# A change to a kernel

A Trainium2 kernel in raw Bass. Each change is traced through the code before it is run; then its result is given, and at the end why.

## The inputs

From the reference program:

~~~python
kernel_name = 'mk_conv_attn_hybrid_d2_conv_nhwc512_r2_f02397'
~~~

The reference program's inputs, by name, type and shape:

~~~text
x: float32 [8, 56, 56, 256]
L0_conv_W_u: float32 [512, 256]
L0_conv_b_u: float32 [512]
L0_conv_W_v: float32 [512, 256]
L0_conv_b_v: float32 [512]
L0_conv_W_o: float32 [256, 512]
L0_conv_b_o: float32 [256]
L0_conv_rpe_in_w: float32 [256, 2]
L0_conv_rpe_in_b: float32 [256]
L0_conv_rpe_h_w: float32 [3, 256, 256]
L0_conv_rpe_h_b: float32 [3, 256]
L0_conv_rpe_out_w: float32 [512, 256]
L0_conv_rpe_out_b: float32 [512]
L1_attn_W_qkv: float32 [768, 256]
L1_attn_W_proj: float32 [256, 256]
L1_attn_b_proj: float32 [256]
L1_ffn_fc1_w: float32 [1024, 256]
L1_ffn_fc1_b: float32 [1024]
L1_ffn_fc2_w: float32 [128, 1024]
L1_ffn_fc2_b: float32 [128]
~~~

## The kernel

This version passes the check below. Parts that the changes do not touch are left out, as marked.

~~~python
from contextlib import ExitStack
import numpy as np
import concourse.bass as bass
from concourse import mybir
F32 = mybir.dt.float32
F32R = mybir.dt.float32r
ACT = mybir.ActivationFunctionType
ALU = mybir.AluOpType
AX = mybir.AxisListType
BATCH, SIDE, CH = 8, 56, 256
TOKENS = SIDE * SIDE
WIDE = 512
TAPS = 2 * SIDE - 1
POINTS = TAPS
FREQ = SIDE
ROWS = 2 * FREQ
TAPS_PAD = 112
HALVES = CH // 128
CHUNK_ROWS = 8
CHUNK = CHUNK_ROWS * SIDE
CHUNKS = TOKENS // CHUNK
# ... lines 22 to 28 stand in the diff
V_SCALE = float((HEAD ** -0.5) * CH // 8)
RMS_EPS = 1e-08
GN_EPS = 1e-05
ATT_EPS = 1e-06
LN_EPS = 1e-05
def angles(a, b):
    return 2.0 * np.pi * ((np.outer(a, b) % POINTS) / POINTS)
def shape_constants():
    pos, freq, full = np.arange(SIDE), np.arange(FREQ), np.arange(POINTS)
    tap = np.arange(TAPS) - (SIDE - 1)
    c = {}
    w = angles(pos, freq)
    row = np.concatenate([np.cos(w), -np.sin(w)], 1)
# ... lines 42 to 60 left out
    c["same_head"] = np.kron(np.eye(128 // HEAD), np.ones((HEAD, HEAD)))
    heads = np.kron(np.eye(128 // HEAD), np.ones((1, HEAD)))
    row_head = np.zeros((128, 32))
    row_head[:, :CHUNKS * 4] = np.tile(heads, (CHUNKS, 1)).T
    c["row_head"] = row_head
    spread = np.zeros((4, 32, CHUNKS, 128))
    for j in range(CHUNKS):
        spread[:, 4 * j:4 * j + 4, j] = heads
    c["spread"] = spread.reshape(128, CHUNKS, 128)
    z_rows = np.zeros((4, 32, HALVES, 128))
# ... lines 71 to 78 stand in the diff
    lo = np.clip(np.floor(at).astype(np.int32), 0, CH // 2 - 2)
    frac = at - lo.astype(np.float32)
    interp = np.zeros((CH, CH // 2), np.float32)
    interp[np.arange(CH), lo] += np.float32(1.0) - frac
    interp[np.arange(CH), lo + 1] += frac
    c["interp"] = interp.reshape(HALVES, 128, 128).transpose(1, 0, 2)
    return {k: np.ascontiguousarray(v, dtype=np.float32) for k, v in c.items()}
def rows_of_chunk(rows, g):
    return rows.rearrange("k b i c -> k (b i) c")[:, bass.ds(g * CHUNK_ROWS, CHUNK_ROWS), :]
def product(nc, out, weights, data, start, stop):
    passes = [(0, 0), (0, 1), (1, 0)]
    for i, (a, b) in enumerate(passes):
        last = nc.tensor.matmul(out, weights[a], data[b], start=start and i == 0, stop=stop and i == len(passes) - 1)
    return last
class Tools:
# ... lines 94 to 99 left out
            self.phase.close()
            self.nc.clear_and_free_semaphores(self.semaphores)
            self.nc.all_engine_barrier()
    def sb(self, name, shape, dtype=F32):
        return self.phase.enter_context(self.nc.sbuf_tensor(f"{self.tag}_{name}", shape, dtype))
    def ps(self, name, shape):
        return self.phase.enter_context(self.nc.psum_tensor(f"{self.tag}_{name}_ps", shape, F32))
    def sem(self, name):
        self.semaphores.append(self.nc.alloc_semaphore(name=f"{self.tag}_{name}"))
# ... lines 109 to 153 stand in the diff
                        sp.dma_start(d["kern_rows"][:, bass.ds((s * 2 + u) * RPE_ROWS, RPE_ROWS), :],
# ... lines 155 to 164 stand in the diff
                        pe.wait_ge(squared, s * PER + n + 1)
# ... lines 166 to 192 stand in the diff
                        pe.wait_ge(row_out, s * TAIL + max(m - 1, 0))
                        nc.tensor.matmul(row_ps[m % 2][:ROWS, :], row_taps[:], coef[m % 2][:],
                                         start=True, stop=True).then_inc(row_mm, 1)
# ... lines 196 to 239 stand in the diff
                        act.wait_ge(row_mm, s * TAIL + m + 1)
                        if r == 0:
                            act.wait_ge(stored[u], s * 16)
# ... lines 243 to 298 stand in the diff
        raw_taps = T.sb("raw_taps", [TAPS, 3, POINTS])
        parts = ("high", "low")
        col_fwd = [T.sb(f"col_fwd_{part}", [2 * SIDE, 2, POINTS], F32R) for part in parts]
        col_taps = [T.sb(f"col_taps_{part}", [TAPS, 3, POINTS], F32R) for part in parts]
        col_inv = T.sb("col_inv", [POINTS, 2, 2 * SIDE])
        taps_in = T.sb("taps_in", [TAPS, 2, WIDE])
        taps = [T.sb(f"taps_{part}", [TAPS, 2, WIDE], F32R) for part in parts]
        v_in = T.sb("v_in", [2 * SIDE, BATCH, WIDE])
        v = [T.sb(f"v_{part}", [2 * SIDE, BATCH, WIDE], F32R) for part in parts]
# ... lines 308 to 316 left out
        (consts_in, high_consts, low_consts, taps_loaded, high_taps, low_taps, high_v, low_v, taps_mm, spec_ready, fwd_mm,
         multiplied, combined, inv_mm, y_ready) = (T.sem(n) for n in names)
        PAIRS = BATCH // 2
        LAG = 2
        v_loaded = [T.sem(f"v_loaded{i}") for i in range(PAIRS)]
        y_stored = [T.sem(f"y_stored{i}") for i in range(PAIRS)]
        HIGH_AHEAD, LOW_AHEAD = 3, 2
        LOOP = (FREQ - 2) // 2
        loads = [(raw_fwd, "col_fwd"), (raw_taps, "col_taps"), (col_inv, "col_inv")]
        splits = [(raw_fwd, col_fwd), (raw_taps, col_taps)]
        SLOTS = 2
        def buffer_free(eng, sem, n):
            eng.wait_ge(sem, n + 1)
        def done(eng, sem, n):
            eng.wait_ge(sem, SLOTS + n + 1)
# ... lines 332 to 339 left out
        def load_taps(eng, k, ahead):
            for part in range(2):
                eng.dma_start(taps_in[:, part, :], d["kern_rows"][ahead + FREQ * part:, 0:TAPS, :][k]).then_inc(taps_loaded, 16)
# ... lines 343 to 347 left out
        def store_y(eng, k, pair):
            for part in range(2):
                eng.dma_start(d["y_rows"][2 * k + part, 2 * pair:2 * pair + 2, :, :].rearrange("b i c -> i b c"),
                              y_out[part * SIDE:(part + 1) * SIDE, 2 * pair:2 * pair + 2, :]).then_inc(y_stored[pair], 16)
        with nc.Block() as block:
# ... lines 353 to 382 left out
            def _(pe):
                pe.wait_ge(consts_in, 16 * len(loads))
                pe.wait_ge(low_consts, len(splits))
# ... lines 386 to 427 left out
            def _(act):
                def split_v(k, pair):
                    act.wait_ge(v_loaded[pair], k * 32 + 32)
                    images = slice(2 * pair, 2 * pair + 2)
                    nc.scalar.activation(v[0][:, images, :], v_in[:, images, :], ACT.Copy).then_inc(high_v, 1)
                def split_taps(k):
                    act.wait_ge(taps_loaded, k * 32 + 32)
                    nc.scalar.activation(taps[0][:], taps_in[:], ACT.Copy).then_inc(high_taps, 1)
# ... lines 436 to 440 left out
                def step(k, i, more, more2):
                    for b in range(BATCH):
# ... lines 443 to 452 left out
                        nc.scalar.activation(y_out[:, b, :], y_ps[b % 2][:2 * SIDE, :], ACT.Copy).then_inc(y_ready, 1)
                act.sem_inc(y_ready, SLOTS)
                act.wait_ge(consts_in, 16 * len(loads))
                for raw, split in splits:
                    nc.scalar.activation(split[0][:], raw[:], ACT.Copy).then_inc(high_consts, 1)
# ... lines 458 to 466 left out
            def _(dve):
                def split_v(k, pair):
                    dve.wait_ge(high_v, k * PAIRS + pair + 1)
                    images = slice(2 * pair, 2 * pair + 2)
                    nc.vector.tensor_tensor(v[1][:, images, :], v_in[:, images, :], v[0][:, images, :].bitcast(F32),
                                            ALU.subtract).then_inc(low_v, 1)
                def split_taps(k):
                    dve.wait_ge(high_taps, k + 1)
                    nc.vector.tensor_tensor(taps[1][:], taps_in[:], taps[0][:].bitcast(F32), ALU.subtract).then_inc(low_taps, 1)
                dve.sem_inc(multiplied, SLOTS)
                for i, (raw, split) in enumerate(splits):
                    dve.wait_ge(high_consts, i + 1)
                    nc.vector.tensor_tensor(split[1][:], raw[:], split[0][:].bitcast(F32), ALU.subtract).then_inc(low_consts, 1)
# ... lines 480 to 482 left out
                def step(k, i, more, more2):
                    dve.wait_ge(spec_ready, k + 1)
                    for b in range(BATCH):
# ... lines 486 to 488 left out
                        nc.vector.tensor_tensor(cross[b % 2][:], v_ps[b % 2][:POINTS, :], spec[i][:, WIDE:],
                                                ALU.mult).then_inc(multiplied, 1)
# ... lines 491 to 500 left out
            def _(pool):
                pool.sem_inc(combined, SLOTS)
                def step(k, i, more, more2):
                    for b in range(BATCH):
                        done(pool, multiplied, k * BATCH + b)
                        buffer_free(pool, inv_mm, k * BATCH + b)
                        nc.gpsimd.tensor_tensor(prod[b % 2][:, :WIDE], direct[b % 2][:, :WIDE], direct[b % 2][:, WIDE:], ALU.subtract)
                        nc.gpsimd.tensor_tensor(prod[b % 2][:, WIDE:], cross[b % 2][:, :WIDE], cross[b % 2][:, WIDE:],
                                                ALU.add).then_inc(combined, 1)
                with pool.Fori(0, LOOP) as s:
                    for i in range(2):
                        step(s * 2 + i, i, True, True)
                last_steps(step)
def stats_phase(nc, d):
    with Tools(nc, "st") as T:
        ident, group_mean = T.sb("ident", [128, 128]), T.sb("group_mean", [128, 128])
# ... lines 517 to 520 left out
        var, root, scale, shift = (T.sb(n, [128, HALVES]) for n in ("var", "root", "scale", "shift"))
# ... lines 522 to 524 left out
        consts_in, transposed, measured, chain, group_mm, rooted, row_mm, rows_made, rows_stored = (
            T.sem(n) for n in ("consts_in", "transposed", "measured", "chain", "group_mm", "rooted", "row_mm",
                               "rows_made", "rows_stored"))
# ... lines 528 to 535 left out
        with nc.Block() as block:
            @block.sync
            def _(sp):
                sp.dma_start(ident[:], d["ident"]).then_inc(consts_in, 16)
                sp.dma_start(group_mean[:], d["group_mean"]).then_inc(consts_in, 16)
                for j in range(CHUNKS):
                    sp.dma_start(x_in[j][:], d["x_tiles"][j]).then_inc(x_loaded[j], 16)
                with sp.Fori(1, BATCH) as b:
                    for j in range(CHUNKS):
                        sp.wait_ge(transposed, (b - 1) * CHUNKS + j + 1)
                        sp.dma_start(x_in[j][:], d["x_tiles"][b * CHUNKS + j]).then_inc(x_loaded[j], 16)
            @block.tensor
            def _(pe):
                pe.wait_ge(consts_in, 32)
                def group_means(b, step):
# ... lines 551 to 557 left out
                    elif step == 5:
                        pe.wait_ge(chain, b * LINKS + 8)
                        for i, col in enumerate((scale, shift)):
                            for h in range(HALVES):
                                at = (i * HALVES + h) * 128
# ... lines 563 to 581 left out
            def _(act):
                with act.Fori(0, BATCH) as b:
                    act.wait_ge(chain, b * LINKS + 5)
                    nc.scalar.activation(root[:], var[:], ACT.Sqrt).then_inc(rooted, 1)
                    act.wait_ge(rows_made, b + 1)
                    for j in range(CHUNKS):
                        act.dma_start(d["gn_rows"][b * CHUNKS + j], rows[0:1, :]).then_inc(rows_stored, 16)
                act.wait_ge(rows_stored, 16 * BATCH * CHUNKS)
# ... lines 590 to 632 left out
def project_phase(nc, d):
    with Tools(nc, "pr") as T:
# ... lines 635 to 640 left out
        ident = T.sb("ident", [128, 128])
# ... lines 642 to 646 left out
        ssum, root, guarded, inv = (T.sb(n, [TILE, 2 * TILES]) for n in ("ssum", "root", "guarded", "inv"))
# ... lines 648 to 664 left out
        loads = [(raw_v, "w_v"), (raw_fwd, "row_fwd"), (v_bias, "v_bias"), (ident, "ident")]
# ... lines 666 to 682 left out
        with nc.Block() as block:
# ... lines 684 to 719 left out
            def _(pool):
# ... lines 721 to 728 left out
                def scale(s, u, first=False):
# ... lines 730 to 793 left out
            def _(act):
# ... lines 795 to 805 left out
                def roots(s):
                    act.wait_ge(squared, 2 * s + 2)
                    act.wait_ge(eps_added, s)
                    nc.scalar.activation(root[:], ssum[:], ACT.Sqrt, scale=1.0 / CH).then_inc(rooted, 1)
# ... lines 810 to 861 left out
            def _(dve):
# ... lines 863 to 870 left out
                def low_xn(s, u):
# ... lines 872 to 874 left out
                    high, low = xn_parts[u]
                    nc.vector.tensor_tensor(low[:], xn_t[u][:], high[:].bitcast(F32), ALU.subtract).then_inc(low_x, 1)
                def bias(chunk, t):
# ... lines 878 to 881 left out
                def low_part(chunk, t):
                    dve.wait_ge(high_v, number(chunk) * TILES + t + 1)
                    high, low = v_parts[t]
# ... lines 885 to 919 left out
def mix_phase(nc, d):
    with Tools(nc, "mx") as T:
# ... lines 922 to 927 left out
        ident = T.sb("ident", [128, 128])
# ... lines 929 to 941 left out
        var, root, inv, shift = ([T.sb(f"{n}{u}", [TILE, TILES]) for u in range(2)] for n in ("var", "root", "inv", "shift"))
        n1 = [T.sb(f"n1{u}", [TILE, TILES, CH]) for u in range(2)]
        n1_t = [T.sb(f"n1_t{u}", [128, HALVES, CHUNK]) for u in range(2)]
        BLOCKS = WIDE // 128
# ... lines 946 to 960 left out
        loads = [(u_bias, "u_bias"), (o_bias, "o_bias"), (row_inv, "row_inv"), (ident, "ident")]
# ... lines 962 to 970 left out
        with nc.Block() as block:
            @block.sync
            def _(sp):
                for tile, name in loads:
                    sp.dma_start(tile[:], d[name]).then_inc(consts_in, 16)
                sp.dma_start(raw_u, d["w_u"]).then_inc(consts_in, 16)
                sp.dma_start(raw_o, d["w_o"]).then_inc(consts_in, 16)
                with sp.Fori(0, PAIRS) as s:
                    for u in range(2):
                        g = s * 2 + u
                        sp.wait_ge(low_x, s * 2)
                        sp.dma_start(xn_in[u][:], d["xn_t"][g]).then_inc(xn_loaded[u], 16)
                        sp.wait_ge(resid_ready, s * 2)
                        sp.dma_start(x_in[u][:], d["x_tiles"][g]).then_inc(x_loaded[u], 16)
                        sp.dma_start(gn[u][:].rearrange("p a c -> p (a c)"), d["gn_rows"][g].to_broadcast([TILE, 2 * CH])
                                     ).then_inc(x_loaded[u], 16)
                        sp.wait_ge(y_mm, s * 2 * BLOCKS)
                        sp.dma_start(y_in[u][:], rows_of_chunk(d["y_rows"], g)).then_inc(y_loaded[u], 16)
            @block.gpsimd
            def _(pool):
                pool.wait_ge(consts_in, 16 * (len(loads) + 2))
                with pool.Fori(0, PAIRS) as s:
                    for u in range(2):
                        g = s * 2 + u
                        pool.wait_ge(x_loaded[u], s * 32 + 32)
                        pool.wait_ge(t1_ready, s * 2 * 2)
                        nc.gpsimd.tensor_tensor(shift1[u][:], gn[u][:, 1, :], o_bias[:], ALU.add)
                        nc.gpsimd.tensor_scalar(scale1[u][:], gn[u][:, 0, :], 1.0, 1.0, ALU.mult, ALU.add).then_inc(row_prep, 1)
                        pool.wait_ge(row_prep, g + 1)
                        nc.gpsimd.tensor_tensor(resid[u][:], x_in[u][:], scale1[u][:].unsqueeze(1).to_broadcast([TILE, TILES, CH]),
                                                ALU.mult).then_inc(scaled_x, 1)
                        pool.wait_ge(scaled_x, g + 1)
                        nc.gpsimd.tensor_tensor(resid[u][:], resid[u][:], shift1[u][:].unsqueeze(1).to_broadcast([TILE, TILES, CH]),
                                                ALU.add).then_inc(resid_ready, 1)
# ... lines 1005 to 1062 left out
            def _(act):
# ... lines 1064 to 1077 left out
                def gates(s, u, blocks):
                    g = 2 * s + u
                    for c in blocks:
# ... lines 1081 to 1083 left out
                        nc.scalar.activation(gate[u][:, c, :], u_ps[c % 2][:, :CHUNK], ACT.Silu,
                                             bias=u_bias[:, c:c + 1]).then_inc(gate_ready, 1)
# ... lines 1086 to 1095 left out
                def roots(s, u):
                    g = 2 * s + u
                    act.wait_ge(var_ready, g + 1)
                    nc.scalar.activation(root[u][:], var[u][:], ACT.Sqrt).then_inc(rooted, 1)
                    act.wait_ge(t1_ready, 2 * g + 2)
                    act.dma_start(d["t1_tiles"][g], t1[u][:]).then_inc(t1_stored[u], 16)
# ... lines 1102 to 1205 left out
def attention_phase(nc, d):
    with Tools(nc, "at") as T:
        NT = CHUNKS * TILES
        HB = 128 // HEAD
        BLOCKS = 4
        GROUP = 32
        COMPACT = BLOCKS * GROUP
        AHEAD = (CHUNKS - 1) * HB
        w_qkv = [T.sb(f"w_qkv_{part}", [128, HALVES, 3 * CH], F32R) for part in ("high", "low")]
        w_proj = T.sb("w_proj", [128, HALVES, CH])
        p_bias = T.sb("p_bias", [TILE, CH])
        ident = T.sb("ident", [128, 128])
# ... lines 1218 to 1222 left out
        n_t = [[T.sb(f"n_t{i}_{part}", [128, HALVES, CHUNK], F32R) for part in ("high", "low")] for i in range(2)]
        qk_t = T.sb("qk_t", [128, BLOCKS, TOKENS])
        k_v = T.sb("k_v", [TILE, NT, 2 * CH])
        part, part2 = (T.sb(n, [128, BLOCKS, CHUNKS]) for n in ("part", "part2"))
# ... lines 1227 to 1232 left out
        rows = [T.sb(f"rows_{part}", [COMPACT, CHUNK], F32R) for part in ("high", "low")]
# ... lines 1234 to 1242 left out
        bank = [T.ps(f"bank{i}", [128, 512]) for i in range(8)]
# ... lines 1244 to 1264 left out
        loads = [(w_proj, "w_proj"), (p_bias, "p_bias"), (ident, "ident"), (same_head, "same_head"),
# ... lines 1266 to 1269 left out
        def window(x, j):
            at = AHEAD - j * HB
# ... lines 1272 to 1284 left out
        with nc.Block() as block:
# ... lines 1286 to 1320 left out
            def _(pool):
                nc.gpsimd.memset(sel[:], 0.0).then_inc(cleared, 1)
                pool.wait_ge(consts_in, 16 * len(loads))
                def image(b, more):
                    for j in range(CHUNKS):
                        pool.wait_ge(t1_loaded[j % 2], (b * PER_SLOT[j % 2] + j // 2 + 1) * 16)
                        nc.gpsimd.tensor_tensor(t1[j % 2][:], t1[j % 2][:], p_bias[:].unsqueeze(1).to_broadcast([TILE, TILES, CH]),
                                                ALU.add).then_inc(t1_biased, 1)
                over_images(pool, image)
            @block.tensor
            def _(pe):
                pe.wait_ge(consts_in, 16 * len(loads))
                pe.wait_ge(split_consts, 3)
                def image(b, more):
# ... lines 1335 to 1424 left out
                    def update(j):
                        if j >= 2:
                            pe.wait_ge(upd_ready, b * UPDS + HALVES * (j - 1))
                        at = j % 2 * HALVES
# ... lines 1429 to 1503 left out
            def _(dve):
# ... lines 1505 to 1509 left out
                def low_part(b, i):
                    dve.wait_ge(high_ready, b * 2 * CHUNKS + i + 1)
                    high, low = n_t[i % 2]
# ... lines 1513 to 1640 left out
def ffn_phase(nc, d):
    with Tools(nc, "ff") as T:
# ... lines 1643 to 1653 left out
        NT = CHUNKS * TILES
        moments = T.sb("moments", [TILE, BATCH, NT, 2])
        var, root = T.sb("var", [TILE, BATCH, NT]), T.sb("root", [TILE, BATCH, NT])
# ... lines 1657 to 1671 left out
            T.sem(n) for n in ("consts_in", "fc1_mm", "fc1_ready", "var_ready", "rooted", "inverted",
                               "shift_ready", "norm_ready", "n2_ready", "base_ready", "sums_ready", "low_mm", "low_ready",
                               "hid_mm", "hid_ready", "new_mm", "change_ready", "up_mm", "out_ready"))
        loaded, stored = ([T.sem(f"{n}{u}") for u in range(2)] for n in ("loaded", "stored"))
        PAIRS = BATCH * CHUNKS // 2
        loads = [(fc1_raw, "fc1"), (interp, "interp"), (fc1_bias, "fc1_bias"), (fc2, "fc2"), (fc2_bias, "fc2_bias"),
# ... lines 1678 to 1689 left out
        with nc.Block() as block:
            @block.sync
            def _(sp):
                for tile, name in loads:
                    sp.dma_start(tile[:], d[name]).then_inc(consts_in, 16)
                for b in range(BATCH):
                    sp.dma_start(moments[:, b], d["t2_moments"][b]).then_inc(consts_in, 16)
                for u in range(2):
                    sp.dma_start(t2[u][:], d["t2_tiles"][u]).then_inc(loaded[u], 16)
                def store(s, u):
                    sp.wait_ge(out_ready, 2 * (2 * s + u + 1))
                    sp.dma_start(d["out"][2 * s + u], out[u][:]).then_inc(stored[u], 16)
                with sp.Fori(0, PAIRS - 1) as s:
                    for u in range(2):
                        sp.wait_ge(base_ready, s * 2 + u + 1)
                        sp.wait_ge(n2_ready, s * 2 + u + 1)
                        sp.dma_start(t2[u][:], d["t2_tiles"][(s + 1) * 2 + u]).then_inc(loaded[u], 16)
                    for u in range(2):
                        store(s, u)
                for u in range(2):
                    store(PAIRS - 1, u)
                for u in range(2):
                    sp.wait_ge(stored[u], 16 * PAIRS)
            @block.gpsimd
            def _(pool):
                def add(s, u):
                    pool.wait_ge(n2_ready, s * 2 + u + 1)
                    nc.gpsimd.tensor_tensor(base[u][:], t2[u][:], n2[u][:], ALU.add).then_inc(base_ready, 1)
                add(0, 0)
                add(0, 1)
                with pool.Fori(0, PAIRS - 1) as s:
                    for u in range(2):
                        pool.wait_ge(out_ready, 2 * (2 * s + u + 1))
                        add(s + 1, u)
            @block.tensor
            def _(pe):
# ... lines 1726 to 1734 left out
                def first_hidden(s, u):
                    pe.wait_ge(low_ready, 2 * s + u + 1)
                    for m in range(FB):
                        hidden(s, u, m)
                def low_band(s, u):
                    g = 2 * s + u
                    pe.wait_ge(sums_ready, g + 1)
                    pe.wait_ge(low_ready, g)
# ... lines 1743 to 1778 left out
            def _(act):
                act.wait_ge(consts_in, 16 * ALL_LOADS)
                for i in range(2):
                    act.wait_ge(fc1_mm, i + 1)
                    nc.scalar.activation(fc1[:, i * 512:(i + 1) * 512], up_ps[i][:], ACT.Copy).then_inc(fc1_ready, 1)
                act.wait_ge(var_ready, 1)
                nc.scalar.activation(root[:], var[:], ACT.Sqrt).then_inc(rooted, 1)
                def take_low(s, u):
                    act.wait_ge(low_mm, 2 * s + u + 1)
                    buffer_used(act, change_ready, s, u)
                    nc.scalar.activation(low[u][:], low_ps[:, :PAIRS_T], ACT.Copy).then_inc(low_ready, 1)
                def front(s, u):
                    take_low(s, u)
                def step(now, after):
# ... lines 1793 to 1795 left out
                    for m in range(NB):
                        act.wait_ge(hid_mm, g * NB + m + 1)
                        nc.scalar.activation(hid[:, m, :], hid_ps[m % FB][:, :PAIRS_T], ACT.Gelu,
                                             bias=fc1_bias[:, m:m + 1]).then_inc(hid_ready, 1)
# ... lines 1800 to 1803 left out
            def _(dve):
                dve.wait_ge(consts_in, 16 * ALL_LOADS)
                nc.vector.tensor_scalar(var[:], moments[:, :, :, 1], LN_EPS, None, ALU.add).then_inc(var_ready, 1)
                dve.wait_ge(rooted, 1)
                flat = "p b n -> p (b n)"
                nc.vector.reciprocal(norms[:, :, 0], root[:].rearrange(flat)).then_inc(inverted, 1)
                dve.wait_ge(inverted, 1)
                nc.vector.scalar_tensor_tensor(out=norms[:, :, 1], in0=moments[:, :, :, 0].rearrange(flat), scalar=-1.0,
                                               in1=norms[:, :, 0], op0=ALU.mult, op1=ALU.mult).then_inc(shift_ready, 1)
                dve.wait_ge(shift_ready, 1)
                def normalise(s, u):
                    g = 2 * s + u
                    buffer_used(dve, n2_ready, s, u)
                    nc.vector.tensor_copy(norm[u][:], norms[:, bass.ds(g * TILES, TILES), :]).then_inc(norm_ready, 1)
# ... lines 1818 to 1829 left out
                def step(now, after):
# ... lines 1831 to 1843 left out
                    for pair in range(TILES // 2):
                        dve.wait_ge(up_mm, 2 * g + pair + 1)
                        nc.vector.tensor_tensor(out[u][:, 2 * pair:2 * pair + 2, :],
                                                up_ps[pair][:TILE, :].rearrange("p (t c) -> p t c", t=2),
                                                base[u][:, 2 * pair:2 * pair + 2, :], ALU.add).then_inc(out_ready, 1)
# ... lines 1849 to 1864 left out
    d["out"] = d["result"].rearrange(flat).rearrange("(g t p) c -> g p t c", t=TILES, p=TILE)
    for phase in (kernel_rows_phase, stats_phase, project_phase, columns_phase, mix_phase, attention_phase, ffn_phase):
        phase(nc, d)
def kernel(**inputs):
    import concourse.bacc as bacc
    from concourse.bass_utils import run_bass_kernel_spmd
    a = {k: np.asarray(v) for k, v in inputs.items()}
    def on_partitions(w):
        return w.reshape(-1, 128, *w.shape[1:]).swapaxes(0, 1)
# ... lines 1874 to 1888 stand in the diff
        "fc1": on_partitions(a[ffn + "fc1_w"].T), "fc1_bias": a[ffn + "fc1_b"].reshape(-1, 128).T,
        "fc2": on_partitions(a[ffn + "fc2_w"].T), "fc2_bias": a[ffn + "fc2_b"][:, None],
        **shape_constants(),
    }
    arrays = {k: np.ascontiguousarray(v) for k, v in arrays.items()}
    nc = bacc.Bacc("TRN2", target_bir_lowering=False, num_devices=1)
    d = {k: nc.dram_tensor(k, v.shape, mybir.dt.from_np(v.dtype), kind="ExternalInput").ap() for k, v in arrays.items()}
    d["result"] = nc.dram_tensor("result", (BATCH, SIDE, SIDE, CH), F32, kind="ExternalOutput").ap()
    program(nc, d)
    return run_bass_kernel_spmd(nc, [arrays], core_ids=[0]).results[0]["result"]
~~~

## The check

Each version is built for the chip and then run in the instruction-level simulator with its race detector on. The run must end, and the outputs must be finite and agree with the reference within bounds. A version can fail by a data race, a semaphore race, a deadlock, NaN or inf, wrong values, a read of memory that it has not written, or a refusal by the build. The simulator fills memory that was never written with NaN and refuses most reads of bytes that still belong to an earlier tile. The race detector takes semaphore waits and drains, with what follows from them, as order. Queue order serves between TensorE's matmuls and transposes, except in the row-tile case below; on another engine it does not order a compute instruction's write after an earlier compute instruction's read, whatever the distance. It also counts as data races, when nothing orders them, two engines on one PSUM bank and 32-partition quadrant, reads included; two matmuls from different row tiles of one tiling mode into one bank and quadrant; and two Pool instructions in which different Q7 cores both read or both write the same 16 partitions, the cores being counted from each operand's start partition. A wait on an engine's compute instruction covers its earlier compute instructions. Most reads of SBUF or PSUM bytes last written under another tensor's name are refused, padding included.

## Change 1, to the kernel above

~~~diff
--- before.py
+++ after.py
@@ -22,7 +22,7 @@
 TILE = 2 * SIDE
 TILES = CHUNK // TILE
 RPE_ROWS = 4
-RPE_CHUNK = RPE_ROWS * TAPS
+RPE_CHUNK = RPE_ROWS * TAPS_PAD
 RPE_LAYERS = 3
 HEAD = 32
 HIDDEN = 1024
@@ -71,8 +71,12 @@
     for h in range(HALVES):
         z_rows[2 + h, :CHUNKS * 4, h] = np.tile(heads, (CHUNKS, 1))
     c["z_rows"] = z_rows.reshape(128, HALVES, 128)
-    p, q = np.meshgrid(np.arange(TAPS_PAD) - (SIDE - 1), tap, indexing="ij")
-    c["coords"] = np.stack([p.ravel(), q.ravel()], 0)
+    reach = np.arange(TAPS_PAD) - (SIDE - 1)
+    p, q = (x.ravel() for x in np.meshgrid(reach, reach, indexing="ij"))
+    c["coords"] = np.stack([p, p, q, q, np.ones_like(p), np.ones_like(p)], 0)
+    row = np.arange(128)
+    c["low_rows"] = -np.stack([row % 2 == 1, row % 32 == 2, row % 32 == 1], 1).astype(np.float32)
+    c["own_row"] = (row[:, None] // 32 == np.arange(RPE_ROWS)).astype(np.float32)
     c["pair_up"] = np.kron(np.eye(CH // 2), np.ones((1, 2))) * 0.5
     c["pair_tok"] = np.kron(np.eye(SIDE), np.ones((2, 1))) * 0.5
     at = np.linspace(0.0, 1.0, CH, dtype=np.float32) * np.float32(CH // 2 - 1)
@@ -109,45 +113,57 @@
         return self.semaphores[-1]
 def kernel_rows_phase(nc, d):
     with Tools(nc, "kr") as T:
-        w_in = T.sb("w_in", [2, CH])
+        raw_in = T.sb("raw_in", [6, CH])
         raw_h = T.sb("raw_h", [128, RPE_LAYERS, HALVES, CH])
         raw_out = T.sb("raw_out", [128, HALVES, WIDE])
+        raw_bias = T.sb("raw_bias", [128, RPE_LAYERS, CH])
+        w_in = [T.sb(f"w_in_{part}", [6, CH], F32R) for part in ("high", "both")]
         w_h = [T.sb(f"w_h_{part}", [128, RPE_LAYERS, HALVES, CH], F32R) for part in ("high", "low")]
         w_out = [T.sb(f"w_out_{part}", [128, HALVES, WIDE], F32R) for part in ("high", "low")]
-        bias = T.sb("bias", [128, RPE_LAYERS + 1, HALVES])
+        bias_rows = [T.sb(f"bias_rows_{part}", [128, RPE_LAYERS, CH], F32R) for part in ("high", "both")]
         out_bias = T.sb("out_bias", [TAPS, WIDE])
         row_taps = T.sb("row_taps", [TAPS, ROWS])
         mean_ch = T.sb("mean_ch", [128, 128])
-        one = T.sb("one", [1, 1])
-        coords = T.sb("coords", [2, TAPS_PAD * TAPS])
-        t = [T.sb(f"t{u}", [128, HALVES, RPE_CHUNK]) for u in range(2)]
+        ident = T.sb("ident", [128, 128])
+        low_rows = T.sb("low_rows", [128, 3])
+        own_row = T.sb("own_row", [128, RPE_ROWS])
+        coords = T.sb("coords", [6, TAPS_PAD * TAPS_PAD])
+        points = [T.sb(f"points{u}", [6, RPE_CHUNK], F32R) for u in range(2)]
         square = [T.sb(f"square{u}", [128, HALVES, RPE_CHUNK]) for u in range(2)]
         rect = [[T.sb(f"rect{u}_{part}", [128, HALVES, RPE_CHUNK], F32R) for part in ("high", "low")] for u in range(2)]
-        root = [T.sb(f"root{u}", [128, RPE_CHUNK]) for u in range(2)]
-        scale = [T.sb(f"scale{u}", [128, RPE_CHUNK]) for u in range(2)]
+        root = [T.sb(f"root{u}", [128, TAPS_PAD]) for u in range(2)]
+        scale = [T.sb(f"scale{u}", [128, TAPS_PAD]) for u in range(2)]
+        scale_high, scale_both = ([T.sb(f"{n}{u}", [128, TAPS_PAD], F32R) for u in range(2)] for n in ("scale_high", "scale_both"))
+        scale_rows = [T.sb(f"scale_rows{u}", [128, RPE_ROWS, TAPS_PAD], F32R) for u in range(2)]
         inv = [T.sb(f"inv{u}", [TAPS, RPE_ROWS]) for u in range(2)]
         coef = [T.sb(f"coef{i}", [TAPS, WIDE]) for i in range(2)]
         rows_out = [T.sb(f"rows_out{u}", [ROWS, RPE_ROWS, WIDE]) for u in range(2)]
-        t_ps = [[T.ps(f"t{u}{h}", [128, 512]) for h in range(2)] for u in range(2)]
+        t_ps = [T.ps(f"t{u}", [128, 1024]) for u in range(2)]
         ms_ps = [T.ps(f"ms{u}", [128, 512]) for u in range(2)]
         row_ps = [T.ps(f"row{i}", [128, 512]) for i in range(2)]
-        COLUMN = 448
-        (consts_in, high_consts, low_consts, layer_done, t_ready, high_ready, low_ready, squared, mean_done, rooted,
-         scale_ready, column_mm, inverted, coef_mm, coef_done, row_mm, row_out) = (T.sem(n) for n in (
-             "consts_in", "high_consts", "low_consts", "layer_done", "t_ready", "high_ready", "low_ready", "squared",
-             "mean_done", "rooted", "scale_ready", "column_mm", "inverted", "coef_mm", "coef_done", "row_mm", "row_out"))
+        COLUMN = 256
+        (consts_in, high_consts, low_consts, points_ready, layer_done, high_ready, low_ready, squared, mean_done, rooted,
+         scaled, scale_split, scale_mixed, scale_ready, column_mm, inverted, coef_mm, coef_done, row_mm, row_out) = (T.sem(n) for n in (
+             "consts_in", "high_consts", "low_consts", "points_ready", "layer_done", "high_ready", "low_ready", "squared",
+             "mean_done", "rooted", "scaled", "scale_split", "scale_mixed", "scale_ready", "column_mm", "inverted", "coef_mm",
+             "coef_done", "row_mm", "row_out"))
         stored = [T.sem(f"stored{u}") for u in range(2)]
         STEPS = TAPS_PAD // RPE_ROWS // 2
         LAYERS = RPE_LAYERS + 1
+        BANK = 512
         PER, TAIL = 2 * LAYERS, 2 * RPE_ROWS
-        loads = [(w_in, "rpe_in"), (raw_h, "rpe_h"), (raw_out, "rpe_out"), (bias, "rpe_bias"), (out_bias, "rpe_out_b"),
-                 (row_taps, "row_taps"), (mean_ch, "mean_ch"), (coords, "coords")]
+        loads = [(raw_in, "rpe_in"), (coords, "coords"), (low_rows, "low_rows"), (own_row, "own_row"), (mean_ch, "mean_ch"),
+                 (raw_h, "rpe_h"), (raw_bias, "rpe_bias"), (raw_out, "rpe_out"), (ident, "ident"), (out_bias, "rpe_out_b"),
+                 (row_taps, "row_taps")]
+        def half(u, h):
+            return t_ps[u][:, h * BANK:h * BANK + RPE_CHUNK]
+        def both_halves(u):
+            return t_ps[u][:].rearrange("p (h n) -> p h n", h=HALVES)[:, :, :RPE_CHUNK]
         with nc.Block() as block:
             @block.sync
             def _(sp):
                 for tile, name in loads:
                     sp.dma_start(tile[:], d[name]).then_inc(consts_in, 16)
-                sp.dma_start(one[:], d["ones"][:1, :1]).then_inc(consts_in, 16)
                 with sp.Fori(0, STEPS) as s:
                     for u in range(2):
                         sp.wait_ge(row_out, s * TAIL + RPE_ROWS * (u + 1))
@@ -155,10 +171,22 @@
                                      rows_out[u][:]).then_inc(stored[u], 16)
                 for u in range(2):
                     sp.wait_ge(stored[u], 16 * STEPS)
+            @block.gpsimd
+            def _(pool):
+                pool.wait_ge(consts_in, 16 * len(loads))
+                def take_points(s, u):
+                    nc.gpsimd.tensor_copy(points[u][:], coords[:, bass.ds((s * 2 + u) * RPE_CHUNK, RPE_CHUNK)]
+                                          ).then_inc(points_ready, 1)
+                for u in range(2):
+                    take_points(0, u)
+                with pool.Fori(1, STEPS) as s:
+                    for u in range(2):
+                        pool.wait_ge(layer_done, s * PER + (u + 1 - PER))
+                        take_points(s, u)
             @block.tensor
             def _(pe):
-                pe.wait_ge(consts_in, 16 * (len(loads) + 1))
-                pe.wait_ge(low_consts, 2)
+                pe.wait_ge(consts_in, 16 * len(loads))
+                pe.wait_ge(low_consts, 4)
                 with pe.Fori(0, STEPS) as s:
                     def mean(n):
                         u = n % 2
@@ -166,27 +194,31 @@
                         if n >= 2:
                             pe.wait_ge(rooted, s * PER + n - 1)
                         for h in range(HALVES):
-                            last = nc.tensor.matmul(ms_ps[u][:, :RPE_CHUNK], mean_ch[:], square[u][:, h, :],
-                                                    start=h == 0, stop=h == HALVES - 1)
+                            for r in range(RPE_ROWS):
+                                last = nc.tensor.matmul(ms_ps[u][r * 32:(r + 1) * 32, :TAPS_PAD], mean_ch[:, :32],
+                                                        square[u][:, h, r * TAPS_PAD:(r + 1) * TAPS_PAD],
+                                                        start=h == 0, stop=h == HALVES - 1)
                         last.then_inc(mean_done, 1)
                     for layer in range(LAYERS):
                         for u in range(2):
                             n = 2 * layer + u
                             if layer == 0:
                                 pe.wait_ge(coef_done, s * TAIL)
+                                pe.wait_ge(points_ready, s * 2 + u + 1)
                                 for h in range(HALVES):
-                                    last = nc.tensor.matmul(t_ps[u][h][:, :RPE_CHUNK], w_in[:, h * 128:(h + 1) * 128],
-                                                            coords[:, bass.ds((s * 2 + u) * RPE_CHUNK, RPE_CHUNK)],
+                                    last = nc.tensor.matmul(half(u, h), w_in[1][:, h * 128:(h + 1) * 128], points[u][:],
                                                             start=True, stop=True)
                             else:
+                                mean(n - 2)
+                                pe.wait_ge(low_ready, (s * PER + n - 2) * HALVES + HALVES)
                                 for k in range(HALVES):
-                                    pe.wait_ge(low_ready, (s * PER + n - 2) * HALVES + k + 1)
                                     for h in range(HALVES):
-                                        last = product(nc, t_ps[u][h][:, :RPE_CHUNK],
-                                                       [w[:, layer - 1, k, h * 128:(h + 1) * 128] for w in w_h],
-                                                       [part[:, k, :] for part in rect[u]], start=k == 0, stop=k == HALVES - 1)
-                                    if k == 0:
-                                        mean(n - 2)
+                                        product(nc, half(u, h), [w[:, layer - 1, k, h * 128:(h + 1) * 128] for w in w_h],
+                                                [part[:, k, :] for part in rect[u]], start=k == 0, stop=False)
+                                pe.wait_ge(scale_ready, s * (PER - 2) + n - 1)
+                                for h in range(HALVES):
+                                    last = nc.tensor.matmul(half(u, h), bias_rows[1][:, layer - 1, h * 128:(h + 1) * 128],
+                                                            scale_rows[u][:].rearrange("p r q -> p (r q)"), start=False, stop=True)
                             last.then_inc(layer_done, 1)
                     def row_pass(m):
                         pe.wait_ge(coef_done, s * TAIL + m + 1)
@@ -196,44 +228,47 @@
                     mean(PER - 2)
                     for u in range(2):
                         pe.wait_ge(low_ready, (s * PER + PER - 1 + u) * HALVES)
+                        pe.wait_ge(squared, s * PER + PER - 1 + u)
                         for r in range(RPE_ROWS):
                             m = RPE_ROWS * u + r
                             if r >= 2:
                                 pe.wait_ge(coef_done, s * TAIL + m - 1)
                             for k in range(HALVES):
-                                last = product(nc, t_ps[u][r % 2][:TAPS, :],
-                                               [part[:, k, r * TAPS:(r + 1) * TAPS] for part in rect[u]],
+                                last = product(nc, t_ps[u][:TAPS, r % 2 * BANK:(r % 2 + 1) * BANK],
+                                               [part[:, k, r * TAPS_PAD:r * TAPS_PAD + TAPS] for part in rect[u]],
                                                [w[:, k, :] for w in w_out], start=k == 0, stop=k == HALVES - 1)
                             last.then_inc(coef_mm, 1)
                             if r == 0:
                                 if u == 0:
                                     mean(PER - 1)
-                                pe.wait_ge(scale_ready, s * PER + PER - 1 + u)
-                                for i in range(RPE_ROWS):
-                                    last = nc.tensor.matmul(ms_ps[u][:TAPS, COLUMN + i:COLUMN + i + 1],
-                                                            scale[u][:1, i * TAPS:(i + 1) * TAPS], one[:], start=True, stop=True)
-                                last.then_inc(column_mm, 1)
+                                pe.wait_ge(scaled, s * PER + PER - 1 + u)
+                                nc.tensor.transpose(ms_ps[u][:TAPS_PAD, COLUMN:COLUMN + 128], scale[u][:], ident[:]
+                                                    ).then_inc(column_mm, 1)
                             if m:
                                 row_pass(m - 1)
                     row_pass(TAIL - 1)
             @block.scalar
             def _(act):
-                act.wait_ge(consts_in, 16 * (len(loads) + 1))
+                act.wait_ge(consts_in, 16 * len(loads))
+                nc.scalar.activation(w_in[0][:], raw_in[:], ACT.Copy).then_inc(high_consts, 1)
                 nc.scalar.activation(w_h[0][:], raw_h[:], ACT.Copy).then_inc(high_consts, 1)
+                nc.scalar.activation(bias_rows[0][:], raw_bias[:], ACT.Copy).then_inc(high_consts, 1)
                 nc.scalar.activation(w_out[0][:], raw_out[:], ACT.Copy).then_inc(high_consts, 1)
                 with act.Fori(0, STEPS) as s:
                     def roots(n):
                         act.wait_ge(mean_done, s * PER + n + 1)
-                        nc.scalar.activation(root[n % 2][:], ms_ps[n % 2][:, :RPE_CHUNK], ACT.Sqrt).then_inc(rooted, 1)
+                        if n >= 2:
+                            act.wait_ge(scaled, s * PER + n - 1)
+                        nc.scalar.activation(root[n % 2][:], ms_ps[n % 2][:, :TAPS_PAD], ACT.Sqrt).then_inc(rooted, 1)
                     for layer in range(LAYERS):
                         for u in range(2):
                             n = 2 * layer + u
+                            act.wait_ge(layer_done, s * PER + n + 1)
                             for h in range(HALVES):
-                                act.wait_ge(t_ready, (s * PER + n) * HALVES + h + 1)
-                                nc.scalar.activation(rect[u][0][:, h, :], t[u][:, h, :], ACT.Relu).then_inc(high_ready, 1)
-                            nc.scalar.activation(square[u][:], t[u][:], ACT.Square).then_inc(squared, 1)
+                                nc.scalar.activation(rect[u][0][:, h, :], half(u, h), ACT.Relu).then_inc(high_ready, 1)
                             if n:
                                 roots(n - 1)
+                            nc.scalar.activation(square[u][:], both_halves(u), ACT.Square).then_inc(squared, 1)
                     roots(PER - 1)
                     for m in range(TAIL):
                         u, r = divmod(m, RPE_ROWS)
@@ -243,56 +278,61 @@
                         nc.scalar.activation(rows_out[u][:, r, :], row_ps[m % 2][:ROWS, :], ACT.Copy).then_inc(row_out, 1)
             @block.vector
             def _(dve):
-                dve.wait_ge(consts_in, 16 * (len(loads) + 1))
-                for i, (raw, w) in enumerate(((raw_h, w_h), (raw_out, w_out))):
-                    dve.wait_ge(high_consts, i + 1)
-                    nc.vector.tensor_tensor(w[1][:], raw[:], w[0][:].bitcast(F32), ALU.subtract).then_inc(low_consts, 1)
+                dve.wait_ge(consts_in, 16 * len(loads))
+                dve.wait_ge(high_consts, 1)
+                nc.vector.scalar_tensor_tensor(out=w_in[1][:], in0=w_in[0][:].bitcast(F32), scalar=low_rows[:6, 0:1], in1=raw_in[:],
+                                               op0=ALU.mult, op1=ALU.add).then_inc(low_consts, 1)
+                dve.wait_ge(high_consts, 2)
+                nc.vector.tensor_tensor(w_h[1][:], raw_h[:], w_h[0][:].bitcast(F32), ALU.subtract).then_inc(low_consts, 1)
+                dve.wait_ge(high_consts, 3)
+                nc.vector.scalar_tensor_tensor(out=bias_rows[1][:], in0=bias_rows[0][:].bitcast(F32), scalar=low_rows[:, 1:2],
+                                               in1=raw_bias[:], op0=ALU.mult, op1=ALU.add).then_inc(low_consts, 1)
+                dve.wait_ge(high_consts, 4)
+                nc.vector.tensor_tensor(w_out[1][:], raw_out[:], w_out[0][:].bitcast(F32), ALU.subtract).then_inc(low_consts, 1)
                 with dve.Fori(0, STEPS) as s:
                     def next_scale(n):
                         u = n % 2
                         dve.wait_ge(rooted, s * PER + n + 1)
-                        dve.wait_ge(t_ready, (s * PER + n + 1) * HALVES)
                         if n < 2:
                             dve.wait_ge(column_mm, s * 2)
-                            nc.vector.tensor_scalar(scale[u][:], root[u][:], RMS_EPS, None, ALU.add).then_inc(scale_ready, 1)
+                            nc.vector.tensor_scalar(scale[u][:], root[u][:], RMS_EPS, None, ALU.add).then_inc(scaled, 1)
                         else:
                             nc.vector.scalar_tensor_tensor(out=scale[u][:], in0=scale[u][:], scalar=RMS_EPS, in1=root[u][:],
-                                                           op0=ALU.mult, op1=ALU.add).then_inc(scale_ready, 1)
+                                                           op0=ALU.mult, op1=ALU.add).then_inc(scaled, 1)
+                        if n < PER - 2:
+                            at = s * (PER - 2) + n + 1
+                            dve.wait_ge(scaled, s * PER + n + 1)
+                            nc.vector.tensor_copy(scale_high[u][:], scale[u][:]).then_inc(scale_split, 1)
+                            dve.wait_ge(scale_split, at)
+                            nc.vector.scalar_tensor_tensor(out=scale_both[u][:], in0=scale_high[u][:].bitcast(F32),
+                                                           scalar=low_rows[:, 2:3], in1=scale[u][:], op0=ALU.mult,
+                                                           op1=ALU.add).then_inc(scale_mixed, 1)
+                            dve.wait_ge(scale_mixed, at)
+                            every = [128, RPE_ROWS, TAPS_PAD]
+                            nc.vector.tensor_tensor(scale_rows[u][:], scale_both[u][:].bitcast(F32).unsqueeze(1).to_broadcast(every),
+                                                    own_row[:].unsqueeze(2).to_broadcast(every), ALU.mult).then_inc(scale_ready, 1)
                     for layer in range(LAYERS):
                         for u in range(2):
                             n = 2 * layer + u
-                            if layer:
-                                next_scale(n - 2)
-                                dve.wait_ge(scale_ready, s * PER + n - 1)
-                            dve.wait_ge(layer_done, s * PER + n + 1)
-                            dve.wait_ge(squared, s * PER + max(n - 1, 0))
-                            dve.wait_ge(low_ready, (s * PER + max(n - 1, 0)) * HALVES)
-                            for h in range(HALVES):
-                                if layer == 0:
-                                    last = nc.vector.tensor_scalar(t[u][:, h, :], t_ps[u][h][:, :RPE_CHUNK],
-                                                                   bias[:, 0, h:h + 1], None, ALU.add)
-                                else:
-                                    last = nc.vector.scalar_tensor_tensor(
-                                        out=t[u][:, h, :], in0=scale[u][:], scalar=bias[:, layer, h:h + 1],
-                                        in1=t_ps[u][h][:, :RPE_CHUNK], op0=ALU.mult, op1=ALU.add)
-                                last.then_inc(t_ready, 1)
                             for h in range(HALVES):
                                 dve.wait_ge(high_ready, (s * PER + n) * HALVES + h + 1)
-                                nc.vector.scalar_tensor_tensor(out=rect[u][1][:, h, :], in0=t[u][:, h, :], scalar=0.0,
+                                nc.vector.scalar_tensor_tensor(out=rect[u][1][:, h, :], in0=half(u, h), scalar=0.0,
                                                                in1=rect[u][0][:, h, :].bitcast(F32), op0=ALU.max,
                                                                op1=ALU.subtract).then_inc(low_ready, 1)
-                    next_scale(PER - 2)
+                                if h == 0 and n:
+                                    next_scale(n - 1)
                     next_scale(PER - 1)
                     for m in range(TAIL):
                         u, r = divmod(m, RPE_ROWS)
                         if r == 0:
                             dve.wait_ge(column_mm, s * 2 + u + 1)
-                            nc.vector.reciprocal(inv[u][:], ms_ps[u][:TAPS, COLUMN:COLUMN + RPE_ROWS]).then_inc(inverted, 1)
+                            nc.vector.reciprocal(inv[u][:], ms_ps[u][:TAPS, COLUMN:COLUMN + 128:32]).then_inc(inverted, 1)
                             dve.wait_ge(inverted, s * 2 + u + 1)
                         dve.wait_ge(coef_mm, s * TAIL + m + 1)
                         dve.wait_ge(row_mm, s * TAIL + max(m - 1, 0))
-                        nc.vector.scalar_tensor_tensor(out=coef[m % 2][:], in0=t_ps[u][r % 2][:TAPS, :], scalar=inv[u][:, r:r + 1],
-                                                       in1=out_bias[:], op0=ALU.mult, op1=ALU.add).then_inc(coef_done, 1)
+                        nc.vector.scalar_tensor_tensor(out=coef[m % 2][:], in0=t_ps[u][:TAPS, r % 2 * BANK:(r % 2 + 1) * BANK],
+                                                       scalar=inv[u][:, r:r + 1], in1=out_bias[:], op0=ALU.mult,
+                                                       op1=ALU.add).then_inc(coef_done, 1)
 def columns_phase(nc, d):
     with Tools(nc, "co") as T:
         raw_fwd = T.sb("raw_fwd", [2 * SIDE, 2, POINTS])
@@ -1874,15 +1914,16 @@
     def every_row(b, rows):
         return np.broadcast_to(b, (rows, b.shape[0]))
     conv, att, ffn = "L0_conv_", "L1_attn_", "L1_ffn_"
-    rpe_bias = np.concatenate([a[conv + "rpe_in_b"][None], a[conv + "rpe_h_b"]], 0)
+    rpe_bias = np.zeros((4, 32, RPE_LAYERS, CH), np.float32)
+    rpe_bias[:, :3] = a[conv + "rpe_h_b"]
     arrays = {
         "x": a["x"],
         "w_u": on_partitions(a[conv + "W_u"].T), "u_bias": a[conv + "b_u"].reshape(-1, 128).T,
         "w_v": on_partitions(a[conv + "W_v"].T), "v_bias": every_row(a[conv + "b_v"], TILE),
         "w_o": on_partitions(a[conv + "W_o"].T), "o_bias": every_row(a[conv + "b_o"], TILE),
-        "rpe_in": a[conv + "rpe_in_w"].T,
+        "rpe_in": np.repeat(np.concatenate([a[conv + "rpe_in_w"].T, a[conv + "rpe_in_b"][None]], 0), 2, axis=0),
         "rpe_h": a[conv + "rpe_h_w"].transpose(0, 2, 1).reshape(RPE_LAYERS, HALVES, 128, CH).transpose(2, 0, 1, 3),
-        "rpe_bias": rpe_bias.reshape(RPE_LAYERS + 1, HALVES, 128).transpose(2, 0, 1),
+        "rpe_bias": rpe_bias.reshape(128, RPE_LAYERS, CH),
         "rpe_out": on_partitions(a[conv + "rpe_out_w"].T), "rpe_out_b": every_row(a[conv + "rpe_out_b"], TAPS),
         "w_qkv": on_partitions(a[att + "W_qkv"].T), "w_proj": on_partitions(a[att + "W_proj"].T),
         "p_bias": every_row(a[att + "b_proj"], TILE),
~~~

### Trace

1. The diff, hunk by hunk.
- `RPE_CHUNK` goes from 4·111 = 444 to 4·112 = 448.
- Constants: `coords` becomes [6, 112·112]; `low_rows` [128,3] and `own_row` [128,4] are new.
- Buffers: `t`, `bias` and `one` go. New are `raw_in`, `raw_bias`, split `w_in` and `bias_rows`, `points`, `scale_high`, `scale_both`, `scale_rows` and `ident`. `t_ps[u]` becomes one [128,1024] tensor, and `half(u, h)` is its bank h. `t_ready` goes; `points_ready`, `scaled`, `scale_split` and `scale_mixed` come.
- A new Pool block copies `coords` into `points[u]`.
- PE: `mean` writes four 32-partition slices of `ms_ps[u]`, a bias matmul closes each layer, and a transpose replaces the column matmuls.
- ACT: Relu and Square read `t_ps[u]` directly; `roots(n - 1)` stands between them.
- DVE: the low part reads `half(u, h)` directly; `next_scale` builds `scale_rows`.
- Host: `rpe_in` becomes [6,256], `rpe_bias` [128,3,256].

2. Constants and space. HALVES = 2, LAYERS = 4, PER = 8, TAIL = 8, STEPS = 112 // 4 // 2 = 14.
- PSUM: `t_ps` 2 × 2 banks, `ms_ps` 2, `row_ps` 2, which makes 8 of 8. `half(u, 0)` is columns 0..447 and `half(u, 1)` columns 512..959, each inside one bank.
- SBUF per partition, in bytes: `coords` 50,176; `raw_h` and `w_h` 18,432; `raw_out` and `w_out` 12,288; the three bias tensors 9,216; `square` 7,168; `rect` 14,336; `rows_out` 16,384; `coef` 4,096; `points` and `scale_rows` 7,168; the three input-weight tensors 3,072; the five small scale and root pairs and constants under 9,000. The total is near 150 KiB against about 208 KiB.
- Last `coords` slice: s = 13, u = 1 starts at 27·448 = 12,096 and ends at 12,544 = 112·112, in bounds.

3. Start-up counts. `loads` has 11 entries, all issued by SP, and every engine waits `16 * len(loads)` = 176, the full total. ACT raises `high_consts` four times; DVE waits 1, 2, 3, 4 in the matching order and raises `low_consts` four times, which `pe.wait_ge(low_consts, 4)` takes. `w_in[1]` and `bias_rows[1]` are therefore written before PE reads them.

4. Pool block. Is `points[u]` rewritten before PE has read it? For s = 1, u = 0 the wait is `layer_done` ≥ 8 + 1 − 8 = 1, the increment on the last layer-0 matmul of s = 0, u = 0; for u = 1 it is 2. For s = 13 the values are 97 and 98. The wait closes the suspicion. PE's `points_ready` ≥ 2s + u + 1 matches one increment per copy. The two copies of s = 0 follow one another with no wait; both start at partition 0 on 6 partitions, so one Q7 core serves both operands. Operands are SBUF only. Whether the builder accepts an F32R output on GpSimd, or an F32R matmul with 6 contraction rows, the Trainium skill does not say; refusal stays a possibility.

5. Waits lost with the removed block. DVE no longer waits on `layer_done`, `squared` or `low_ready` in the layer loop. Before, DVE alone read `t_ps` and both engines then read SBUF `t[u]`. Now both read PSUM. First trip, s = 0, n = 0, u = 0:
- PE writes `half(0, 0)` and `half(0, 1)`; `layer_done` = 1.
- ACT: `act.wait_ge(layer_done, 1)`, Relu on `half(0, 0)` (`high_ready` 1), Relu on `half(0, 1)` (`high_ready` 2), no `roots` since n = 0, then `activation(square[u][:], both_halves(u), ACT.Square)`, which reads columns 0..447 of both banks on all 128 partitions.
- DVE: `dve.wait_ge(high_ready, 1)`, then `scalar_tensor_tensor(out=rect[0][1][:, 0, :], in0=half(0, 0), ...)`; then `high_ready` ≥ 2 and the same read of `half(0, 1)`.

6. Is ACT's Square ordered against these DVE reads? DVE's waits cover only the Relus, which precede the Square, and DVE has no `squared` wait left in the printed loop. ACT passes no wait between the second Relu and the Square at n = 0, so nothing places it after `low_ready`. The Trainium skill, page PSUM — Partial Sum Buffer, states that any two engines on one bank and quadrant collide, a ScalarE read against a VectorE read included, and the check counts this as a data race. ACT's Square and DVE's read of `half(0, 0)` share bank 0 of `t_ps[0]` in all four quadrants with no order on any schedule.

7. Later trips. For n = 3 `roots(2)` waits `mean_done` ≥ 3 and `scaled` ≥ 1 before the Square on `t_ps[1]`. `mean(2)` is issued at n = 4, ahead of that layer's `low_ready` wait, and `scaled` 1 comes from n = 1. Neither reaches DVE's n = 3 reads, so the conflict recurs on later layers too.

8. Could a deadlock come first? PE runs n = 0 and n = 1 on `coef_done` ≥ 0 and `points_ready` ≥ 1, 2, all met. At n = 2 `mean(0)` needs `squared` ≥ 1, which ACT gave at n = 0. ACT at n = 1 waits in `roots(0)` for `mean_done` 1, which follows. PE then needs `low_ready` ≥ 2 (DVE n = 0) and `scale_ready` ≥ 1, which DVE gives in `next_scale(0)` after `rooted` 1. At n = 3 `mean(1)` needs `squared` 2, issued after `roots(0)`. The chain advances. `scale_ready` rises for n = 0..5, six per step, and PE waits s·6 + 1..6.

9. PE overwrites of `t_ps[u]`. For layer ≥ 1, `mean(n - 2)` waits `squared` ≥ s·8 + n − 1 and the next line waits `low_ready` ≥ 2(s·8 + n − 1), covering both readers of n − 2. The tail adds `squared` ≥ s·8 + 7 + u beside its `low_ready` wait. Layer 0 waits `coef_done` ≥ 8s. These overwrites are ordered.

10. `mean` and the transpose. Each slice r is a separate quadrant, so `start=h == 0` clears only that slice's bits, and h = 1 accumulates correctly. `roots` reads `[:, :112]` on 128 partitions, all written. The transpose writes partitions 0..111, columns 256..383, after `scaled` ≥ s·8 + 7 + u, which follows `rooted` for the same buffer, so ACT's Sqrt is finished. The reciprocal reads columns 256, 288, 320, 352 on 111 partitions after `column_mm`; they hold `scale` partitions 0, 32, 64, 96, one per row r.

11. Values. `low_rows[:, 0]` is −1 on odd rows, giving raw on even rows and raw − high on odd rows, matched by `p, p, q, q, 1, 1`. In each quadrant, bias rows 0, 1, 2 carry high, high, low, and scale rows carry high, low, high: three product terms, with zero bias on the other rows. The algebra holds.

12. Weighing. Space, bounds, counts and the PE overwrites close. The finding is the unordered pair of step 6: ACT's Square on `both_halves(0)` against DVE's read of `half(0, 0)`, certain on every schedule and met on the first layer of the first phase. A build refusal over the F32R operands of step 4 would come earlier but is only possible and rests on no printed rule. The forecast is a PSUM bank conflict reported as a data race.

Verdict before the run: it fails with a data race (chance of passing: 4 in 100).

### Result

The version failed with a data race.

~~~text
PsumBankConflict: PSUM bank conflict (core 0): DVE READ(kr_t0_ps) and the earlier Activation READ(kr_t0_ps) both use PSUM bank 0, partitions 0-31, and nothing orders them: the earlier instruction is Activation instruction #7 and engine DVE is only synchronized with Activation instructions through #5.
Prior Instruction I-498 : ACT Activation out=[dt.float32@kr_square0_set:[[896, 128], [1, 896]]] in=[dt.float32@kr_t0_ps_set:[[1024, 128], [512, 2], [1, 448]], 0, 1, 0] func=ActivationFunctionType.Square  update:S[kr_squared]++1
Current Instruction I-608 : DVE TensorScalarPtr wait:S[kr_high_ready]>=R[DVE_tmp_605] out=[dt.float32r@kr_rect0_low_set:[[896, 128], [1, 448]]] in=[dt.float32@kr_t0_ps_set:[[1024, 128], [1, 448]], 0, dt.float32@kr_rect0_high_set:[[896, 128], [1, 448]]] op0=AluOpType.max reverse0=False op1=AluOpType.subtract reverse1=False apply_transpose=False is_tensor_scalar_addr=False is_scalar_tensor_tensor=True is_tensor_tensor_scan=False negate_second_output=False  update:S[kr_low_ready]++1
~~~

## Trying a fix

Step 6 found it. Bank 0 of kr_t0_ps is read by Activation's Square, its instruction #7, and by DVE's low-part read; the message's "through #5" is DVE's coverage through its high_ready wait, which stops at a Relu. ACT must hold the Square until both low parts have finished.

~~~diff
--- before.py
+++ after.py
@@ -269,4 +269,5 @@
                             if n:
                                 roots(n - 1)
+                            act.wait_ge(low_ready, (s * PER + n + 1) * HALVES)
                             nc.scalar.activation(square[u][:], both_halves(u), ACT.Square).then_inc(squared, 1)
                     roots(PER - 1)
~~~

The wait counts both low-part reads of block n, so the Square follows them on both banks. The risk is a cycle: DVE calls next_scale(n - 1) between the halves and needs rooted, but roots(n - 1) precedes the new wait, and its mean needs only the previous Square. The recount through n = 7 and the tail advances. No space or semaphore is added; a second hidden fault remains the main doubt. Chance of passing: 88 in 100.

The patched version passed the check.

The run confirms that `act.wait_ge(low_ready, (s * PER + n + 1) * HALVES)` cures the fault; the patched version was not run on a chip. The Square can no longer run beside either low part, where a shared bank was the fault, nor beside `next_scale(n - 1)` between them. Moving the Square before the Relus would also serve, since DVE's `high_ready` waits would then cover it; "ACT must hold the Square" is therefore too strong. "its mean needs only the previous Square" is false: `mean(n - 1)` also follows layer matmuls in PE's queue and, from `mean(2)` on, waits for `rooted`.

## Why change 1 failed

The deciding rule comes from the Trainium skill, PSUM — Partial Sum Buffer: two engines on one bank and quadrant collide, a ScalarE read against a VectorE read included. The page reports measured error 1004 and wrong data for colliding readers, so on a chip the run could end with that error and wrong values whenever the reads overlap. In the earlier kernel only DVE read `t_ps`; ACT read the SBUF copy `t[u]`, where two readers are harmless.

The trace in hindsight. Steps 5 and 6 decided it and hold. One phrase of step 1 is false: a bias matmul closes layers 1 to 3 only, since layer 0 takes its bias through the rows of ones in `coords`. Step 3's "every engine waits" is false of SP, which issues the loads and has no `consts_in` wait; the other four engines wait. Step 4's doubt about F32R on GpSimd and the 6-row matmul is settled for the build: the version reached simulation. Step 7's later conflicts were not reported separately, since the run stopped at the first. Step 11's algebra is supported by the patched version's simulator run only.

To carry over. When a change removes an SBUF staging copy so that ScalarE and VectorE both read a PSUM tensor, list every access to each bank and 32-partition quadrant and check that each pair from different engines is ordered one way or the other. The later access must stand behind a wait that covers, directly or through other engines, the earlier access, a later compute instruction of its engine or a drain of that engine. Read against read counts.
